# A change to a kernel

A Trainium2 kernel in Tile for eight cores. Each change is traced through the code before it is run; then its result is given, and at the end why.

## The inputs

From the reference program:

~~~python
kernel_name = 'mk_flamingo_gated_d1_seqx_r4_7ec5dc'
~~~

The reference program's inputs, by name, type and shape, before any split over the cores:

~~~text
x: bfloat16 [32, 112, 256]
ctx_512: bfloat16 [32, 375, 128]
g_xattn: bfloat16 [1]
g_ffn: bfloat16 [1]
L0_xattn_Wq: bfloat16 [256, 256]
L0_xattn_bq: bfloat16 [256]
L0_xattn_Wk: bfloat16 [128, 256]
L0_xattn_bk: bfloat16 [256]
L0_xattn_Wv: bfloat16 [128, 256]
L0_xattn_bv: bfloat16 [256]
L0_xattn_Wo: bfloat16 [256, 256]
L0_xattn_bo: bfloat16 [256]
L0_ffn_Wg: bfloat16 [256, 8]
L0_ffn_W1: bfloat16 [8, 256, 1024]
L0_ffn_b1: bfloat16 [8, 1024]
L0_ffn_W2: bfloat16 [8, 1024, 256]
L0_ffn_b2: bfloat16 [8, 256]
~~~

## The kernel

This version passes the check below.

~~~python
import numpy as np
import ml_dtypes
import concourse.bass as bass
from concourse import mybir
dt = mybir.dt
AF = mybir.ActivationFunctionType
ALU = mybir.AluOpType
AX = mybir.AxisListType
BF, F32 = dt.bfloat16, dt.float32
ALL = ("core_a", "core_b", "hbm")
NB, LQ, LK, DM, DI, NH, DK = 4, 112, 375, 256, 128, 16, 16
KC = 125
NTOK, CAP, FF = 3584, 896, 1024
ROUNDS = 5
BIG = 8192.0
def input_shard_spec():
    return {
        "x": (ALL, None, None),
        "ctx_512": (ALL, None, None),
        "L0_ffn_W1": (ALL, None, None),
        "L0_ffn_b1": (ALL, None),
        "L0_ffn_W2": (ALL, None, None),
        "L0_ffn_b2": (ALL, None),
    }
def _tables():
    p = np.arange(128)
    bf = np.zeros((128, 704), np.float32)
    bf[:, 0:128] = np.eye(128)
    bf[:, 128:256] = np.arange(128)[None, :]
    bf[:, 256:384] = 1.0
    lt = (p[:, None] % 16 == 0) & (p[:, None] // 16 < p[None, :] // 16)
    bf[:, 384:512] = lt
    rowid = np.zeros((128, 32), np.int64)
    for b in range(4):
        for r in range(8):
            rowid[:, b * 8 + r] = r * 448 + np.minimum(p, 111) * 4 + b
    bf[:, 512:544] = rowid // 64
    bf[:, 544:576] = rowid % 64
    bf[:, 576:592] = (p[:, None] % 16) == np.arange(16)[None, :]
    bf[:, 592:599] = np.arange(7)[None, :]
    f = np.zeros((128, 160), np.float32)
    f[:, 0:128] = np.eye(128)
    f[:, 128] = (p // 16) % 2 == 0
    f[:, 129] = (p // 16) % 2 == 1
    f[:, 130] = 224.0 * (p // 16) + BIG - 1.0
    for k in range(ROUNDS):
        f[:, 132 + k] = 2.0 / 17.0 ** (k + 1)
        f[:, 140 + k] = (p % 16 + 1) * 2.0 / 17.0 ** (k + 1)
    for m in range(4):
        bf[:, 608 + m] = (p // 16) % 4 == m
    return bf.astype(ml_dtypes.bfloat16), f
def kernel(tc, ins, outs):
    nc = tc.nc
    v, a, g, t, sp = nc.vector, nc.scalar, nc.gpsimd, nc.tensor, nc.sync
    tb_np, tf_np = _tables()
    tb_d = nc.inline_tensor(tb_np, name="tabb")
    tf_d = nc.inline_tensor(tf_np, name="tabf")
    Hall = nc.dram_tensor("h_all", [NTOK, DM], BF)
    Dd = nc.dram_tensor("d_own", [NTOK, DM], BF)
    Hv = Hall[:, :].rearrange("(r p b) f -> r p b f", r=8, p=LQ)
    Dv = Dd[:, :].rearrange("(s p b) f -> s p b f", s=8, p=LQ)
    RG = [list(range(8))]
    with tc.sbuf_pool(name="sb", bufs=1) as sb, tc.psum_pool(name="ps", bufs=1) as ps:
        def S(shape, dtype, name, bufs=1):
            return sb.tile(shape, dtype, name=name, tag=name, bufs=bufs)
        def W(shape, dtype, name):
            return ps.tile(shape, dtype, name=name, tag="w", bufs=3)
        def W2(shape, dtype, name):
            return ps.tile(shape, dtype, name=name, tag="po", bufs=1)
        x_sb = S([LQ, NB, DM], BF, "x_sb")
        ctx = S([KC, 12, DI], BF, "ctx")
        wk = S([128, DM], BF, "wk")
        wv = S([128, DM], BF, "wv")
        wq = S([128, 2, DM], BF, "wq")
        wo = S([128, 2, DM], BF, "wo")
        tb = S([128, 704], BF, "tb")
        tf = S([128, 160], F32, "tf")
        wg = S([128, 2, 8], BF, "wg")
        bqc = S([128, 2], BF, "bqc")
        bvc = S([128, 2], BF, "bvc")
        bor = S([1, DM], BF, "bor")
        gg = S([128, 2], BF, "gg")
        w1 = S([128, 2, FF], BF, "w1")
        w2 = S([128, 8, DM], BF, "w2")
        b1c = S([128, 8], BF, "b1c")
        b2r = S([1, DM], BF, "b2r")
        zt = S([128, 1792], BF, "zt")
        vpad = S([KC, 12, NH, 32], BF, "vpad")
        eps = S([LQ, 1], F32, "eps")
        half = S([LQ, 1], F32, "half")
        ctx_v = ins["ctx_512"][:, :, :].rearrange("b (c p) d -> p (b c) d", p=KC)
        x_v = ins["x"][:, :, :].rearrange("b p d -> p b d")
        sp.dma_start(x_sb[:, 0:1, :], x_v[:, 0:1, :])
        a.dma_start(ctx[:, 0:3, :], ctx_v[:, 0:3, :])
        sp.dma_start(tb[:, 0:128], tb_d[:, 0:128])
        a.dma_start(tb[:, 608:612], tb_d[:, 608:612])
        a.dma_start(wk[:], ins["L0_xattn_Wk"][:, :])
        a.dma_start(ctx[:, 3:12, :], ctx_v[:, 3:12, :])
        sp.dma_start(wq[:], ins["L0_xattn_Wq"][:, :].rearrange("(c p) n -> p c n", p=128))
        g.dma_start(bqc[:], ins["L0_xattn_bq"][:].rearrange("(c p) -> p c", p=128))
        sp.dma_start(tf[:], tf_d[:, :])
        sp.dma_start(x_sb[:, 1:4, :], x_v[:, 1:4, :])
        sp.dma_start(wv[:], ins["L0_xattn_Wv"][:, :])
        sp.dma_start(bvc[:], ins["L0_xattn_bv"][:].rearrange("(c p) -> p c", p=128))
        sp.dma_start(wo[:], ins["L0_xattn_Wo"][:, :].rearrange("(c p) n -> p c n", p=128))
        sp.dma_start(bor[:], ins["L0_xattn_bo"][:].rearrange("(o n) -> o n", o=1))
        sp.dma_start(gg[:, 0:1], ins["g_xattn"][:].rearrange("(o n) -> o n", o=1).broadcast_to([128, 1]))
        sp.dma_start(gg[:, 1:2], ins["g_ffn"][:].rearrange("(o n) -> o n", o=1).broadcast_to([128, 1]))
        sp.dma_start(tb[:, 128:608], tb_d[:, 128:608])
        sp.dma_start(wg[:], ins["L0_ffn_Wg"][:, :].rearrange("(c p) n -> p c n", p=128))
        ident, iota128 = tb[:, 0:128], tb[:, 128:256]
        onesm, ltri = tb[:, 256:384], tb[:, 384:512]
        thi, tlo = tb[:, 512:544], tb[:, 544:576]
        maskj, iota7 = tb[:, 576:592], tb[:, 592:599]
        identf = tf[:, 0:128]
        fin = S([LQ, NB, 8, DM], BF, "fin")
        L = S([128, NB, LQ], F32, "L")
        Lr = S([128, NB * LQ], F32, "Lr")
        Rcv = S([LQ, NB, 8, DM], BF, "Rcv")
        wu = S([128, 512], BF, "wu")
        v.memset(wu[:], 0.5)
        cm = tc.collective(replica_groups=RG, shared_outs=[Hall[:, :], Lr[:], Rcv[:], fin[:]], sems=13)
        with cm as cc:
            s_h, s_l, s_d, s_f = cc.sems[0:4], cc.sems[4], cc.sems[5:9], cc.sems[9:13]
            xn = S([LQ, NB, DM], BF, "xn")
            xnT = S([128, 2, NB, LQ], BF, "xnT")
            qp = S([128, 2, 4, NB, LQ], BF, "qp")
            q0 = S([128, 2, NB, LQ], BF, "q0")
            bq2 = S([128, 2], F32, "bq2")
            bqm = S([128, 4], F32, "bqm")
            msk = S([128, 4], F32, "msk")
            ctxT = S([128, 12, KC], BF, "ctxT")
            kT = S([128, 2, 12, KC], BF, "kT")
            x1 = S([LQ, NB, DM], F32, "x1")
            hrow = S([LQ, NB, DM], BF, "hrow")
            hT = S([128, 2, NB, LQ], BF, "hT")
            bo2 = S([1, DM], BF, "bo2")
            bo3 = S([LQ, DM], F32, "bo3")
            xb = S([LQ, NB, DM], F32, "xb")
            ones1 = onesm[0:1, 0:128]
            wgr = S([128, 2, 8, 16], BF, "wgr")
            tg = S([128, 2], F32, "tg")
            b12 = S([128, 8], F32, "b12")
            wgc = S([128, 2, 1], BF, "wgc")
            wgs = S([128, 1], BF, "wgs")
            rr = S([128, 1], F32, "rr")
            lo = S([128, 1], F32, "lo")
            stp = S([128, ROUNDS], F32, "stp")
            jst = S([128, ROUNDS], F32, "jst")
            def stats_v(src):
                st = S([LQ, 6], F32, "lnst", 4)
                mv = S([LQ, 2], F32, "lnmv", 4)
                v.bn_stats(st[:], src)
                v.bn_aggr(mv[:], st[:])
                return mv
            def stats_a(mv):
                rs = S([LQ, 1], F32, "lnrs", 4)
                a.activation(rs[:], mv[:, 1:2], AF.Ln, bias=eps[:])
                a.activation(rs[:], rs[:], AF.Exp, scale=-0.5)
                return mv, rs
            def stats_g(mv):
                rs = S([LQ, 1], F32, "lnrs", 4)
                g.tensor_scalar(rs[:], mv[:, 1:2], 1e-5, None, ALU.add)
                g.tensor_tensor(rs[:], rs[:], half[:], ALU.pow)
                return mv, rs
            def lnapply(eng, src, dst, mr):
                eng.tensor_scalar(dst, src, mr[0][:, 0:1], mr[1][:], ALU.subtract, ALU.mult)
            def x_tr(b):
                pt = W([128, 2, LQ], BF, "ptx")
                for c in range(2):
                    t.transpose(pt[:, c, :], xn[:, b, 128 * c : 128 * c + 128], ident[:LQ, :LQ])
                v.tensor_copy(xnT[:, :, b, :], pt[:])
            def q_mm(b0, b1, hh, eng):
                n = (b1 - b0) * LQ
                pq = W([128, n], F32, "pq")
                for c in range(2):
                    t.matmul(pq[:], wq[:, c, 128 * hh : 128 * hh + 128], xnT[:, c, b0:b1].rearrange("p b i -> p (b i)"), start=c == 0, stop=c == 1)
                dst = q0[:, hh, b0:b1].rearrange("p b i -> p (b i)")
                if eng is a:
                    a.activation(dst, pq[:], AF.Identity, bias=bq2[:, hh : hh + 1])
                else:
                    v.tensor_scalar(dst, pq[:], bq2[:, hh : hh + 1], None, ALU.add)
            def q_mask(b0, b1, hh, eng=g):
                n = b1 - b0
                eng.tensor_tensor(
                    qp[:, hh, :, b0:b1].rearrange("p m b i -> p m (b i)"),
                    q0[:, hh, b0:b1].rearrange("p b i -> p (b i)").unsqueeze(1).broadcast_to([128, 4, n * LQ]),
                    tb[:, 608:612].unsqueeze(2).broadcast_to([128, 4, n * LQ]),
                    ALU.mult,
                )
            def warm(k, n=256, late=False):
                wt = W([128, 512], F32, "wt") if late else ps.tile([128, 512], F32, name="wt", tag="st", bufs=2)
                for _ in range(k):
                    t.matmul(wt[:, 0:n], wu[:, 0:128], wu[:, 0:n], start=True, stop=True)
            def ctx_tr(b, eng):
                pt = W([128, 3, 128], BF, "ptc")
                for c in range(3):
                    t.transpose(pt[:, c, :KC], ctx[:, 3 * b + c, :], ident[:KC, :KC])
                if eng is a:
                    a.activation(ctxT[:, 3 * b : 3 * b + 3, :], pt[:, :, :KC], AF.Copy)
                else:
                    v.tensor_copy(ctxT[:, 3 * b : 3 * b + 3, :], pt[:, :, :KC])
            def k_proj(b, hh, eng):
                pk = W([128, 3 * KC], F32, "pk")
                t.matmul(pk[:], wk[:, 128 * hh : 128 * hh + 128], ctxT[:, 3 * b : 3 * b + 3, :].rearrange("p c k -> p (c k)"), start=True, stop=True)
                dst = kT[:, hh, 3 * b : 3 * b + 3, :].rearrange("p c k -> p (c k)")
                if eng is a:
                    a.activation(dst, pk[:], AF.Copy)
                else:
                    v.tensor_copy(dst, pk[:])
            def v_proj(b, c):
                pv = W([KC, DM], F32, "pv")
                t.matmul(pv[:], ctxT[:, 3 * b + c, :], wv[:], start=True, stop=True)
                v.tensor_copy(vpad[:, 3 * b + c, :, 0:DK], pv[:].rearrange("p (h d) -> p h d", h=NH))
            sts, pTs, pos_ = {}, {}, {}
            def scores(s):
                b, c, hh = s // 6, s % 6 // 2, s % 2
                st = ps.tile([KC, 2, 512], F32, name="st", tag="st", bufs=2)
                sts[s] = st
                for j in range(2):
                    r0 = 64 * j
                    t.matmul(
                        st[:, j, 0:448].rearrange("p (a i) -> p a i", a=4),
                        kT[r0 : r0 + 64, hh, 3 * b + c, :],
                        qp[r0 : r0 + 64, hh, :, b, :],
                        start=True,
                        stop=True,
                        tile_position=(r0, 0),
                    )
            def expo(s):
                pT = S([KC, 2, 448], BF, "pT", 4)
                pTs[s] = pT
                a.activation(pT[:], sts[s][:, :, 0:448], AF.Exp, scale=0.25)
            def pv_mm(s):
                b, c, hh = s // 6, s % 6 // 2, s % 2
                if s % 6 == 0:
                    pos_[b] = W2([128, 4, LQ], F32, "po")
                po = pos_[b]
                for jj in range(2):
                    G = 2 * hh + jj
                    for j in range(4):
                        t.matmul(
                            po[32 * j : 32 * j + 32, G, :],
                            vpad[:, 3 * b + c, 4 * G + j, :],
                            pTs[s][:, jj, 112 * j : 112 * j + 112],
                            start=s % 6 == 0 and jj == 0,
                            stop=s % 6 == 5 and jj == 1,
                            tile_position=(0, 32 * j),
                        )
            fs = {}
            def f_oT(b):
                oT = S([128, 4, LQ], BF, "oT", 2)
                v.tensor_copy(oT[:], pos_[b][:])
                fs[b, "oT"] = oT
            def f_at(b):
                oT = fs[b, "oT"]
                pn = W([LQ, 4, 4, 32], BF, "pn")
                for G in range(4):
                    t.transpose(pn[:, G].rearrange("p j d -> p (j d)"), oT[:, G, :], ident)
                rc = S([LQ, 16], F32, "rc", 2)
                pn2 = pn[:].rearrange("p g j d -> p (g j) d")
                v.reciprocal(rc[:], pn2[:, :, DK])
                at = S([LQ, NH, DK], BF, "at", 2)
                v.tensor_tensor(at[:], pn2[:, :, 0:DK], rc[:].unsqueeze(2).broadcast_to([LQ, NH, DK]), ALU.mult)
                fs[b, "at"] = at
            def f_aT(b):
                at = fs[b, "at"]
                pa = W([128, 2, LQ], BF, "pa")
                for c in range(2):
                    t.transpose(pa[:, c, :], at[:].rearrange("p h d -> p (h d)")[:, 128 * c : 128 * c + 128], ident[:LQ, :LQ])
                aT = S([128, 2, LQ], BF, "aT", 2)
                v.tensor_copy(aT[:], pa[:])
                fs[b, "aT"] = aT
            def f_x1(b):
                aT = fs[b, "aT"]
                py = W([LQ, DM], F32, "py")
                for c in range(2):
                    t.matmul(py[:], aT[:, c, :], wo[:, c, :], start=c == 0, stop=c == 1)
                v.scalar_tensor_tensor(x1[:, b, :], py[:], tg[:LQ, 0:1], xb[:, b, :], ALU.mult, ALU.add)
            def f_st(b):
                fs[b, "mv"] = stats_v(x1[:, b, :])
            def f_ln(b):
                mr = (stats_a if b >= NB - 2 else stats_g)(fs[b, "mv"])
                lnapply(v, x1[:, b, :], hrow[:, b, :], mr)
                i_h.append(cc.remote_dma_broadcast_einops(Hv[:, :, b], hrow[:, b], remote_sem=s_h[b], repeat="R p f -> S R p f", exact_deps=True))
            i_h = []
            def f_hT(b):
                ph = W([128, 2, LQ], BF, "ph")
                for c in range(2):
                    t.transpose(ph[:, c, :], hrow[:, b, 128 * c : 128 * c + 128], ident[:LQ, :LQ])
                v.tensor_copy(hT[:, :, b, :], ph[:])
            def f_L(b):
                pl = W([128, LQ], F32, "pl")
                for c in range(2):
                    t.matmul(pl[:], wgr[:, c].rearrange("p e j -> p (e j)"), hT[:, c, b, :], start=c == 0, stop=c == 1)
                v.tensor_copy(L[:, b, :], pl[:])
            def tg1():
                v.tensor_scalar(tg[:], gg[:], 2.0, 60.0, ALU.mult, ALU.min)
            def tg2():
                a.activation(tg[:], tg[:], AF.Exp)
                v.tensor_scalar(tg[:], tg[:], 1.0, None, ALU.add)
                v.reciprocal(tg[:], tg[:])
                g.tensor_scalar(tg[:], tg[:], -2.0, 1.0, ALU.mult, ALU.add)
            def bo2f():
                pb = W([1, DM], F32, "pb")
                for c in range(2):
                    t.matmul(pb[:], bvc[:, c : c + 1], wo[:, c, :], start=c == 0, stop=c == 1)
                v.tensor_tensor(bo2[:], pb[:], bor[:], ALU.add)
            def bo3f():
                pb = W([LQ, DM], F32, "pb3")
                t.matmul(pb[:], ones1[:, :LQ], bo2[:], start=True, stop=True)
                v.tensor_scalar(bo3[:], pb[:], tg[:LQ, 0:1], None, ALU.mult)
            def xbf():
                for b in range(NB):
                    g.tensor_tensor(xb[:, b], x_sb[:, b, :], bo3[:], ALU.add)
            def misc2a():
                pid = g.partition_id()
                g.tensor_copy(wgc[:], wg[:, :, bass.ds(pid, 1)])
                wg2 = S([128, 2], F32, "wg2")
                g.tensor_tensor(wg2[:], wgc[:].rearrange("p c o -> p (c o)"), wgc[:].rearrange("p c o -> p (c o)"), ALU.mult)
                g.tensor_tensor(wgs[:], wg2[:, 0:1], wg2[:, 1:2], ALU.add)
            def misc2b():
                pw = W([128, 1], F32, "pw")
                t.matmul(pw[:], onesm, wgs[:], start=True, stop=True)
                v.tensor_scalar(rr[:], pw[:], 1e-20, 16.3 * 16.3, ALU.add, ALU.mult)
                a.activation(rr[:], rr[:], AF.Ln)
                a.activation(rr[:], rr[:], AF.Exp, scale=0.5)
                g.tensor_scalar(lo[:], rr[:], -1.0, None, ALU.mult)
                g.tensor_scalar(stp[:], tf[:, 132 : 132 + ROUNDS], rr[:], None, ALU.mult)
                g.tensor_scalar(jst[:], tf[:, 140 : 140 + ROUNDS], rr[:], None, ALU.mult)
            ET = mybir.EngineType
            with tc.manual_schedule(engines={ET.PE, ET.Activation, ET.DVE, ET.Pool}):
                g.memset(eps[:], 1e-5)
                g.memset(half[:], -0.5)
                a.preload_act_table_set("natural_log_exp_and_others")
                v.memset(vpad[:, 0:3], 0.0)
                v.memset(vpad[:, 0:3, :, DK : DK + 1], 1.0)
                warm(7, 512)
                v.tensor_copy(bq2[:], bqc[:])
                g.tensor_copy(msk[:], tb[:, 608:612])
                g.tensor_tensor(bqm[:], bqc[:, 1:2].broadcast_to([128, 4]), tb[:, 608:612], ALU.mult)
                mrs = [stats_a(stats_v(x_sb[:, 0, :]))]
                g.memset(vpad[:, 3:12, :, DK:32], 0.0)
                ctx_tr(0, a)
                warm(1)
                lnapply(v, x_sb[:, 0, :], xn[:, 0, :], mrs[0])
                x_tr(0)
                k_proj(0, 0, a)
                warm(2)
                q_mm(0, 1, 0, v)
                pq = W([128, LQ], F32, "pq")
                for c in range(2):
                    t.matmul(pq[:], wq[:, c, 128:256], xnT[:, c, 0, :], start=c == 0, stop=c == 1)
                q_mask(0, 1, 0, v)
                k_proj(0, 1, v)
                warm(3)
                for m in range(4):
                    a.activation(qp[:, 1, m, 0], pq[:], AF.Identity, bias=bqm[:, m : m + 1], scale=msk[:, m : m + 1])
                mrs.append(stats_g(stats_v(x_sb[:, 1, :])))
                g.memset(vpad[:, 3:12, :, DK : DK + 1], 1.0)
                ctx_tr(1, v)
                warm(4)
                scores(0)
                v_proj(0, 0)
                lnapply(v, x_sb[:, 1, :], xn[:, 1, :], mrs[1])
                scores(1)
                F = [[] for _ in range(34)]
                F[0] = [lambda: mrs.append(stats_g(stats_v(x_sb[:, 2, :])))]
                F[1] = [lambda: x_tr(1), lambda: k_proj(1, 0, v), lambda: v_proj(0, 1), lambda: mrs.append(stats_g(stats_v(x_sb[:, 3, :]))), tg1]
                F[3] = [lambda: q_mm(1, 2, 0, v), lambda: q_mm(1, 2, 1, v), lambda: q_mask(1, 2, 1), lambda: q_mask(1, 2, 0, v), lambda: k_proj(1, 1, v), lambda: lnapply(g, x_sb[:, 2, :], xn[:, 2, :], mrs[2]), tg2]
                F[4] = [lambda: lnapply(g, x_sb[:, 3, :], xn[:, 3, :], mrs[3])]
                F[5] = [lambda: v_proj(0, 2), lambda: v_proj(1, 0), bo2f, lambda: ctx_tr(2, v), lambda: x_tr(2)]
                F[7] = [lambda: q_mm(2, 3, 0, v), lambda: q_mm(2, 3, 1, v), lambda: q_mask(2, 3, 0), lambda: q_mask(2, 3, 1), lambda: x_tr(3)]
                F[13] = [lambda: q_mm(3, 4, 0, v), lambda: q_mm(3, 4, 1, v), lambda: q_mask(3, 4, 0), lambda: q_mask(3, 4, 1)]
                F[6] = [bo3f]
                F[9] = [xbf, lambda: g.tensor_copy(wgr[:], wg[:].unsqueeze(3).broadcast_to([128, 2, 8, 16]))]
                F[15] = [misc2a]
                for b in range(1, 5):
                    s0 = 6 * b
                    F[s0] = [lambda b=b: f_oT(b - 1)] + F[s0]
                    qs = F[s0 + 1]
                    F[s0 + 1] = []
                    if b < 4:
                        F[s0 + 1] += [lambda b=b: v_proj(b, 1)]
                    if b < 3:
                        F[s0 + 1] += [lambda b=b: k_proj(b + 1, 0, v)]
                    F[s0 + 1] += [lambda b=b: f_at(b - 1)] + qs
                    F[s0 + 3] += [lambda b=b: f_aT(b - 1)]
                    F[s0 + 5] += [lambda b=b: f_x1(b - 1)]
                    F[s0 + (6 if b == 3 else 5)] += [lambda b=b: f_st(b - 1)]
                    if b > 1:
                        F[s0 + 1] += [lambda b=b: f_ln(b - 2)]
                        F[s0 + 3] += [lambda b=b: f_hT(b - 2)]
                        F[s0 + 5] += [lambda b=b: f_L(b - 2)]
                    if b < 4:
                        F[s0 + 3] += [lambda b=b: v_proj(b, 2)]
                    if b < 3:
                        F[s0 + 3] += [lambda b=b: k_proj(b + 1, 1, v)]
                        F[s0 + 5] += [lambda b=b: v_proj(b + 1, 0)]
                    if b == 1:
                        F[s0 + 5] += [lambda b=b: ctx_tr(b + 2, v)]
                F[29] += [lambda: f_ln(3)]
                F[30] += [lambda: f_hT(3), lambda: f_L(3), misc2b]
                F[16] += [lambda: v.tensor_copy(b12[:], b1c[:])]
                for s in range(34):
                    if s < 24:
                        expo(s)
                    if s >= 1 and s + 1 < 24:
                        scores(s + 1)
                    if s % 2 == 0 and 2 <= s <= 24:
                        pv_mm(s - 2)
                        pv_mm(s - 1)
                    for f in F[s]:
                        f()
                    if s == 7:
                        g.memset(zt[:], 0.0)
                        for i in range(4):
                            sp.dma_start(Dd[896 * i : 896 * (i + 1), :].rearrange("(p r) f -> p (r f)", p=128), zt[:])
                        sp.dma_start(b1c[:], ins["L0_ffn_b1"][0, :].rearrange("(c p) -> p c", p=128))
                        sp.dma_start(w1[:], ins["L0_ffn_W1"][0, :, :].rearrange("(c p) n -> p c n", p=128))
                        sp.dma_start(w2[:], ins["L0_ffn_W2"][0, :, :].rearrange("(c p) n -> p c n", p=128))
                        sp.dma_start(b2r[:], ins["L0_ffn_b2"][:, :])
            for b in range(NB):
                cc.wait_inc(s_h[b], i_h[b], acquire=[Hall[:, :]])
            il = cc.remote_dma_broadcast_einops(Lr[:], L[:].rearrange("p b i -> p (b i)"), remote_sem=s_l, rearrange="R (S p) f -> S (R p) f")
            cc.wait_inc(s_l, il, acquire=[Lr[:]])
            junk = S([128, 448], BF, "junk")
            j16 = S([128, 16], BF, "j16")
            for k in range(ROUNDS):
                thr = S([128, 1], F32, "thr", 2)
                cnt = S([128, 1], F32, "cnt", 2)
                cmj = S([128, 16], BF, "cmj", 2)
                m = S([128, 1], F32, "m", 2)
                v.tensor_tensor(thr[:], lo[:], jst[:, k : k + 1], ALU.add)
                v.tensor_scalar(junk[:], Lr[:], thr[:], -224.0, ALU.is_ge, ALU.add, accum_out=cnt[:])
                v.tensor_scalar(cmj[:], maskj, cnt[:], None, ALU.mult)
                pc = W([128, 16], F32, "pc")
                t.matmul(pc[:], onesm, cmj[:], start=True, stop=True)
                v.tensor_scalar(j16[:], pc[:], -896.0, 0.0, ALU.is_ge, ALU.add, accum_out=m[:])
                lo2 = S([128, 1], F32, "lo2", 2)
                v.scalar_tensor_tensor(lo2[:], m[:], stp[:, k : k + 1], lo[:], ALU.mult, ALU.add)
                lo = lo2
            mask = S([128, 448], F32, "mask")
            cnt = S([128, 1], F32, "cnt", 2)
            v.tensor_scalar(mask[:], Lr[:], lo[:], -224.0, ALU.is_ge, ALU.add, accum_out=cnt[:])
            cb = S([128, 1], BF, "cb")
            v.tensor_copy(cb[:], cnt[:])
            po_ = W([128, 1], F32, "po_")
            t.matmul(po_[:], ltri, cb[:], start=True, stop=True)
            off = S([128, 1], F32, "off")
            v.tensor_tensor(off[:], po_[:], tf[:, 130:131], ALU.add)
            onesf = S([128, 448], BF, "onesf")
            g.memset(onesf[:], 1.0)
            cs = S([128, 448], F32, "cs")
            v.tensor_tensor_scan(cs[:], onesf[:], mask[:], off[:], ALU.mult, ALU.add)
            pos = S([128, NB, LQ], F32, "pos")
            v.scalar_tensor_tensor(pos[:].rearrange("p b i -> p (b i)"), mask[:], -BIG, cs[:], ALU.mult, ALU.add)
            pp = W([LQ, NB, 8, 16], F32, "pp")
            for b in range(NB):
                t.transpose(pp[:, b].rearrange("p r j -> p (r j)"), pos[:, b, :], identf)
            posi = S([LQ, 32], dt.int32, "posi")
            v.tensor_copy(posi[:].rearrange("p (b r) -> p b r", b=NB), pp[:, :, :, 0])
            hii = S([LQ, 32], dt.int32, "hii")
            loi = S([LQ, 32], dt.int32, "loi")
            v.tensor_scalar(hii[:], posi[:], 7, None, ALU.logical_shift_right)
            v.tensor_scalar(loi[:], posi[:], 127, None, ALU.bitwise_and)
            hif = S([LQ, 32], BF, "hif")
            lof = S([LQ, 32], F32, "lof")
            v.tensor_copy(hif[:], hii[:])
            v.tensor_copy(lof[:], loi[:])
            bm = S([LQ, 32, 7], BF, "bm")
            v.tensor_tensor(bm[:], hif[:].unsqueeze(2).broadcast_to([LQ, 32, 7]), iota7[:LQ].unsqueeze(1).broadcast_to([LQ, 32, 7]), ALU.is_equal)
            b14 = S([LQ, 32, 2, 7], BF, "b14")
            v.tensor_tensor(b14[:, :, 0, :], bm[:], thi[:LQ].unsqueeze(2).broadcast_to([LQ, 32, 7]), ALU.mult)
            v.tensor_tensor(b14[:, :, 1, :], bm[:], tlo[:LQ].unsqueeze(2).broadcast_to([LQ, 32, 7]), ALU.mult)
            pi = W2([128, 2, 7], F32, "pi")
            for c in range(32):
                ac = S([LQ, 128], BF, "ac", 8)
                v.tensor_scalar(ac[:], iota128[:LQ], lof[:, c : c + 1], None, ALU.is_equal)
                t.matmul(pi[:].rearrange("p a k -> p (a k)"), ac[:], b14[:, c].rearrange("p a k -> p (a k)"), start=c == 0, stop=c == 31)
            il_ = S([128, 7], F32, "il_")
            v.tensor_copy(il_[:], pi[:, 1, :])
            idx = S([128, 7], dt.uint32, "idx")
            v.scalar_tensor_tensor(idx[:], pi[:, 0, :], 64.0, il_[:], ALU.mult, ALU.add)
            yg = S([128, 7, DM], BF, "yg")
            for k in range(7):
                g.indirect_dma_start(yg[:, k, :], None, Hall[:, :], bass.IndirectOffsetOnAxis(ap=idx[:, k : k + 1], axis=0))
            xT = S([128, 2, CAP], BF, "xT")
            gt = S([128, 7], F32, "gt")
            groups = [(0, 2), (2, 4), (4, 7)]
            scat = []
            for k0, k1 in groups:
                N = 128 * (k1 - k0)
                pg = W2([128, 4], F32, "pg")
                for k in range(k0, k1):
                    pt = W([128, 2, 128], BF, "ptg")
                    for c in range(2):
                        t.transpose(pt[:, c, :], yg[:, k, 128 * c : 128 * c + 128], ident)
                    v.tensor_copy(xT[:, :, 128 * k : 128 * k + 128], pt[:])
                    for c in range(2):
                        t.matmul(pg[:, k - k0 : k - k0 + 1], xT[:, c, 128 * k : 128 * k + 128], wgc[:, c, :], start=c == 0, stop=c == 1)
                hid = S([128, 8, 384], BF, "hid", 2)
                for f2 in range(4):
                    pf = ps.tile([128, 2, 512], F32, name="pf", tag="st", bufs=2)
                    for ff in range(2):
                        f = 2 * f2 + ff
                        for c in range(2):
                            t.matmul(pf[:, ff, 0:N], w1[:, c, 128 * f : 128 * f + 128], xT[:, c, 128 * k0 : 128 * k1], start=c == 0, stop=c == 1)
                        a.activation(hid[:, f, 0:N], pf[:, ff, 0:N], AF.Gelu, bias=b12[:, f : f + 1])
                a.activation(gt[:, k0:k1], pg[:, 0 : k1 - k0], AF.Tanh, scale=0.5)
                v.tensor_scalar(gt[:, k0:k1], gt[:, k0:k1], 0.5, 0.5, ALU.mult, ALU.add)
                v.tensor_scalar(gt[:, k0:k1], gt[:, k0:k1], tg[:, 1:2], None, ALU.mult)
                for k in range(k0, k1):
                    py = W([128, DM], F32, "py2")
                    for f in range(8):
                        t.matmul(py[:], hid[:, f, 128 * (k - k0) : 128 * (k - k0) + 128], w2[:, f, :], start=f == 0, stop=False)
                    t.matmul(py[:], ones1, b2r[:], start=False, stop=True)
                    ys = S([128, DM], BF, "ys", 4)
                    v.tensor_scalar(ys[:], py[:], gt[:, k : k + 1], None, ALU.mult)
                    sc = g.indirect_dma_start(Dd[:, :], bass.IndirectOffsetOnAxis(ap=idx[:, k : k + 1], axis=0), ys[:], None)
                    for o in scat:
                        tc.declare_no_dep(sc.ins, o.ins, reason="scatter rows are disjoint")
                    scat.append(sc)
            for b in range(NB):
                i3 = cc.remote_dma_broadcast_einops(Rcv[:, b], Dv[:, :, b], remote_sem=s_d[b], rearrange="R S p f -> S p R f")
                cc.wait_inc(s_d[b], i3, acquire=[Rcv[:, b]])
            res = S([LQ, NB, DM], BF, "res")
            for b in range(NB):
                pr = W([LQ, DM], F32, "pr")
                for r in range(8):
                    t.matmul(pr[:], ident[:LQ, :LQ], Rcv[:, b, r, :], start=r == 0, stop=r == 7)
                v.tensor_tensor(res[:, b, :], pr[:], x1[:, b, :], ALU.add)
                i5 = cc.remote_dma_broadcast_einops(fin[:, b], res[:, b], remote_sem=s_f[b], repeat="R p f -> S p R f")
                cc.wait_inc(s_f[b], i5, acquire=[fin[:, b]])
                ov = outs[0][:, :, :].rearrange("(r b) p f -> p b r f", r=8)
                sp.dma_start(ov[:, b], fin[:, b])
~~~

## The check

Each version is built for the chip and then run in the instruction-level simulator with its race detector on. The run must end, and the outputs must be finite and agree with the reference within bounds. A version can fail by a data race, a semaphore race, a deadlock, NaN or inf, wrong values, a read of memory that it has not written, or a refusal by the build. The simulator fills memory that was never written with NaN and refuses most reads of bytes that still belong to an earlier tile. Tile gives a tile its slot at its first write; tiles of one tag take their slots in the order in which the code first writes them, while other ready work may be reordered; a deadlock over slots is found when the kernel is built.

## Change 1, to the kernel above

~~~diff
--- before.py
+++ after.py
@@ -278,10 +278,10 @@
                     t.matmul(py[:], aT[:, c, :], wo[:, c, :], start=c == 0, stop=c == 1)
                 v.scalar_tensor_tensor(x1[:, b, :], py[:], tg[:LQ, 0:1], xb[:, b, :], ALU.mult, ALU.add)
             def f_st(b):
-                fs[b, "mv"] = stats_v(x1[:, b, :])
+                mv = stats_v(x1[:, b, :])
+                fs[b, "mr"] = (stats_a if b >= NB - 2 else stats_g)(mv)
             def f_ln(b):
-                mr = (stats_a if b >= NB - 2 else stats_g)(fs[b, "mv"])
-                lnapply(v, x1[:, b, :], hrow[:, b, :], mr)
+                lnapply(v, x1[:, b, :], hrow[:, b, :], fs[b, "mr"])
                 i_h.append(cc.remote_dma_broadcast_einops(Hv[:, :, b], hrow[:, b], remote_sem=s_h[b], repeat="R p f -> S R p f", exact_deps=True))
             i_h = []
             def f_hT(b):
@@ -310,9 +310,8 @@
                 pb = W([LQ, DM], F32, "pb3")
                 t.matmul(pb[:], ones1[:, :LQ], bo2[:], start=True, stop=True)
                 v.tensor_scalar(bo3[:], pb[:], tg[:LQ, 0:1], None, ALU.mult)
-            def xbf():
-                for b in range(NB):
-                    g.tensor_tensor(xb[:, b], x_sb[:, b, :], bo3[:], ALU.add)
+            def xbf(b):
+                g.tensor_tensor(xb[:, b], x_sb[:, b, :], bo3[:], ALU.add)
             def misc2a():
                 pid = g.partition_id()
                 g.tensor_copy(wgc[:], wg[:, :, bass.ds(pid, 1)])
@@ -332,6 +331,8 @@
             with tc.manual_schedule(engines={ET.PE, ET.Activation, ET.DVE, ET.Pool}):
                 g.memset(eps[:], 1e-5)
                 g.memset(half[:], -0.5)
+                g.memset(zt[:], 0.0)
+                g.memset(vpad[:, 3:12, :, DK:32], 0.0)
                 a.preload_act_table_set("natural_log_exp_and_others")
                 v.memset(vpad[:, 0:3], 0.0)
                 v.memset(vpad[:, 0:3, :, DK : DK + 1], 1.0)
@@ -340,7 +341,6 @@
                 g.tensor_copy(msk[:], tb[:, 608:612])
                 g.tensor_tensor(bqm[:], bqc[:, 1:2].broadcast_to([128, 4]), tb[:, 608:612], ALU.mult)
                 mrs = [stats_a(stats_v(x_sb[:, 0, :]))]
-                g.memset(vpad[:, 3:12, :, DK:32], 0.0)
                 ctx_tr(0, a)
                 warm(1)
                 lnapply(v, x_sb[:, 0, :], xn[:, 0, :], mrs[0])
@@ -369,11 +369,15 @@
                 F[1] = [lambda: x_tr(1), lambda: k_proj(1, 0, v), lambda: v_proj(0, 1), lambda: mrs.append(stats_g(stats_v(x_sb[:, 3, :]))), tg1]
                 F[3] = [lambda: q_mm(1, 2, 0, v), lambda: q_mm(1, 2, 1, v), lambda: q_mask(1, 2, 1), lambda: q_mask(1, 2, 0, v), lambda: k_proj(1, 1, v), lambda: lnapply(g, x_sb[:, 2, :], xn[:, 2, :], mrs[2]), tg2]
                 F[4] = [lambda: lnapply(g, x_sb[:, 3, :], xn[:, 3, :], mrs[3])]
-                F[5] = [lambda: v_proj(0, 2), lambda: v_proj(1, 0), bo2f, lambda: ctx_tr(2, v), lambda: x_tr(2)]
+                F[5] = [lambda: v_proj(0, 2), lambda: v_proj(1, 0), bo2f, lambda: ctx_tr(2, v)]
+                F[6] += [lambda: x_tr(2)]
                 F[7] = [lambda: q_mm(2, 3, 0, v), lambda: q_mm(2, 3, 1, v), lambda: q_mask(2, 3, 0), lambda: q_mask(2, 3, 1), lambda: x_tr(3)]
                 F[13] = [lambda: q_mm(3, 4, 0, v), lambda: q_mm(3, 4, 1, v), lambda: q_mask(3, 4, 0), lambda: q_mask(3, 4, 1)]
                 F[6] = [bo3f]
-                F[9] = [xbf, lambda: g.tensor_copy(wgr[:], wg[:].unsqueeze(3).broadcast_to([128, 2, 8, 16]))]
+                F[8] = [lambda: xbf(0)]
+                F[10] = [lambda: xbf(1)]
+                F[16] = [lambda: xbf(2), lambda: xbf(3)]
+                F[9] = [lambda: g.tensor_copy(wgr[:], wg[:].unsqueeze(3).broadcast_to([128, 2, 8, 16]))]
                 F[15] = [misc2a]
                 for b in range(1, 5):
                     s0 = 6 * b
@@ -413,7 +417,6 @@
                     for f in F[s]:
                         f()
                     if s == 7:
-                        g.memset(zt[:], 0.0)
                         for i in range(4):
                             sp.dma_start(Dd[896 * i : 896 * (i + 1), :].rearrange("(p r) f -> p (r f)", p=128), zt[:])
                         sp.dma_start(b1c[:], ins["L0_ffn_b1"][0, :].rearrange("(c p) -> p c", p=128))
~~~

### Trace

1. The diff, hunk by hunk.
- `f_st`/`f_ln`: the `stats_a`/`stats_g` call moves from `f_ln` to `f_st`, and the key `"mv"` becomes `"mr"`. This touches tags `lnst`, `lnmv`, `lnrs` (4 slots each), `x1` and `hrow`.
- `xbf` becomes `xbf(b)`, one batch per call, touching `xb`, `x_sb` and `bo3`.
- `g.memset(zt[:], 0.0)` and `g.memset(vpad[:, 3:12, :, DK:32], 0.0)` are issued first on Pool, after `eps` and `half`.
- The old `vpad` memset after `mrs = [...]` is removed.
- The `F` lists: `x_tr(2)` leaves `F[5]`; `F[6] += [lambda: x_tr(2)]` is added; `F[8]`, `F[10]` and `F[16]` get `xbf`; `F[9]` keeps only the `wgr` copy.
- The `zt` memset at `s == 7` is removed.

2. Does any `f_ln(b)` run before `fs[b, "mr"]` exists? The loop puts `f_st(b - 1)` at `F[s0 + 5]`, or `F[s0 + 6]` for b = 3. So f_st(0) is at 11, f_st(1) at 17, f_st(2) at 24 and f_st(3) at 29. `f_ln(b - 2)` is at `F[s0 + 1]` for b = 2, 3, 4, which gives f_ln(0) at 13, f_ln(1) at 19 and f_ln(2) at 25. `F[29] += [lambda: f_ln(3)]` is appended after the loop, behind f_st(3). For b = 4, `F[24] = [f_oT(3)] + F[24]` keeps f_st(2). Every key is set before its use.

3. Can four `lnrs` slots block? Calls in order are stats 0 (ACT), 1, 2, 3 (Pool), then `x1` batches 0, 1 (Pool) and 2, 3 (ACT). The fifth first write needs the slot of the first, whose last reader is the `lnapply` of batch 0, emitted before the scores begin. The sixth needs the slot read by `lnapply` of `xn` batch 1, which is also before the scores. The seventh and eighth need the readers of `xn` batches 2 and 3, at F[3] and F[4]. All these readers precede s = 11 in each queue, so no cycle forms. The ACT `Ln` at s = 24 stands after the last `expo(23)`, and it waits on Vector work emitted earlier in the same F list. That closes.

4. Is `xb` written before `f_x1` reads it? `bo3f` sits in F[6], and `xbf(0)` at 8 precedes f_x1(0) at 11. `xbf(1)` at 10 precedes f_x1(1) at 17. `xbf(2)` and `xbf(3)` at 16 precede f_x1(2) at 23 and f_x1(3) at 29. The assignments `F[8] =`, `F[10] =` and `F[16] =` hit empty lists. The later `F[16] += [... b12 ...]` appends, so nothing is lost there. The operands are SBUF only on Pool, as the Trainium skill's PSUM page requires, since GpSimd is barred from PSUM.

5. Do the moved memsets lose an order? `zt` is [128, 1792] bf16, written once by Pool. The four `sp.dma_start(Dd[...], zt[:])` at s = 7 read it later in trace order, so Tile carries the read-after-write edge. `vpad[:, 3:12, :, DK:32]` covers columns 16..31; the later `g.memset(vpad[:, 3:12, :, DK : DK + 1], 1.0)` overwrites column 16 and is still emitted after it, with a tracked write-after-write. `v_proj` writes columns 0..15. The removed lines carry no explicit wait. Nothing is lost.

6. What do the `F` lists contain at the end? In execution order:
- `F = [[] for _ in range(34)]`, so F[6] is [].
- `F[5] = [v_proj(0, 2), v_proj(1, 0), bo2f, ctx_tr(2, v)]`, with no `x_tr(2)`.
- `F[6] += [lambda: x_tr(2)]` makes F[6] a one-entry list.
- `F[7] = [q_mm(2, 3, 0, v), q_mm(2, 3, 1, v), ..., x_tr(3)]`.
- `F[13] = [...]`.
- `F[6] = [bo3f]`: a plain assignment, not an addition.

That last line stands unchanged as a context line below the new `+=`. It rebinds F[6] to a new list, and the list holding `x_tr(2)` is dropped. For b = 1 the loop runs `F[s0] = [f_oT(0)] + F[s0]` with s0 = 6, so F[6] ends as [f_oT(0), bo3f].

7. Does another call write `xnT[:, :, 2, :]`? The only writer of `xnT` is `v.tensor_copy(xnT[:, :, b, :], pt[:])` in `x_tr`. Its calls are `x_tr(0)` in the prologue, `x_tr(1)` in F[1] and `x_tr(3)` in F[7]. `x_tr(2)` is now never invoked. The loop over b adds `v_proj`, `k_proj`, `f_*` and `ctx_tr`, and never `x_tr`. So batch 2 of `xnT` is never written.

8. Who reads it? At s = 7, after `f_oT`'s successors in that list (`v_proj(1, 1)`, `k_proj(2, 0, v)`, `f_at(0)`), the saved `qs` runs `q_mm(2, 3, 0, v)`. There `b0:b1` is 2:3 and n = 112, and the moving operand is `xnT[:, c, 2:3]`. The tile is [128, 2, 4, 112] bf16, so for c = 0 the elements are 224..335 of each partition, and for c = 1 they are 672..783. Neither range has been written. The second call with hh = 1 reads the same bytes.

9. Could those bytes hold something else? `xnT` has its own tag with bufs=1 in `sb`, and its slot is taken at the first write, by x_tr(0). No other tile shares that tag, so the bytes are unwritten memory rather than an earlier tile's remains, and the simulator holds NaN there. The matmul would spread NaN through `pq`, `q0[:, hh, 2:3]` and `qp`, to `scores(12)` onward. The root event is the read of never-written bytes, by the first `t.matmul` of `q_mm(2, 3, 0, v)`.

10. Does the missing call stall something earlier? `x_tr(2)` took one `w` slot and one Vector copy; removing it leaves a first write and its readers out together, so no waiter is orphaned. `xn[:, 2, :]` is simply written by `lnapply` on Pool and never read. No hang comes first.

11. Forecast. Steps 2 to 5 close: the split statistics, the split `xbf` and the early memsets keep their orders. Step 6 is certain on every schedule: `F[6] = [bo3f]` discards `x_tr(2)`, and at s = 7 the query projection of batch 2 reads `xnT` bytes that nothing wrote. The failure should show as a read of unwritten memory; NaN further along is the same fault seen later.

Verdict before the run: it reads memory that it has not written, or goes out of bounds (chance of passing: 2 in 100).

### Result

The version read memory that it had not written, or went out of bounds.

~~~text
concourse.bass_interp.WorkerFailure: Worker process crashed during simulation: 1 (exit code 1), 2 (exit code 1), 3 (exit code 1), 4 (exit code 1), 5 (exit code 1), 6 (exit code 1), 7 (exit code 1), 8 (exit code 1)
Worker 1 raised RuntimeError: Attempt to read data for sbuf tensor xnT_149 (id: 33) accessed memory that's uninitialized
(The other workers' errors are in this exception's `raised`, and on stderr.)
~~~

## Trying a fix

Step 6 found it: `F[6] = [bo3f]` discards the added `x_tr(2)`. The message's `xnT_149` is the `xnT` whose batch 2 `q_mm(2, 3, 0, v)` reads unwritten, on all 8 workers. Appending `bo3f` keeps both calls and the intended move to F[6].

~~~diff
--- before.py
+++ after.py
@@ -374,5 +374,5 @@
                 F[7] = [lambda: q_mm(2, 3, 0, v), lambda: q_mm(2, 3, 1, v), lambda: q_mask(2, 3, 0), lambda: q_mask(2, 3, 1), lambda: x_tr(3)]
                 F[13] = [lambda: q_mm(3, 4, 0, v), lambda: q_mm(3, 4, 1, v), lambda: q_mask(3, 4, 0), lambda: q_mask(3, 4, 1)]
-                F[6] = [bo3f]
+                F[6] += [bo3f]
                 F[8] = [lambda: xbf(0)]
                 F[10] = [lambda: xbf(1)]
~~~

F[6] becomes `f_oT(0)`, `x_tr(2)`, `bo3f`. The transposes follow the Pool `lnapply` of batch 2 at F[3] and precede `q_mm(2, 3, 0, v)` at s = 7. The other new assignments, F[8], F[10] and F[16], replace empty lists. The restored call adds one `w` tile among three slots, and the Vector copy behind it frees that tile. The remaining risk is an unseen second fault after the first stop; it looks small. Chance of passing: 96 in 100.

The patched version passed the check.

The pass confirms that keeping both entries in F[6] removes the uninitialized read; it tests no hunk of the change alone, and the patched version was not run on a chip. This is a cure: it adds no wait and gives up no part of the change. By the code, placing `F[6] = [bo3f]` above the `+=` would also serve (not run). The message prints the read of worker 1 alone; that the other seven met the same read follows from the code, which issues these calls alike on every core.

## Why change 1 failed

The deciding rule is Python list rebinding, which the code shows: a plain assignment to a list slot drops whatever an earlier `+=` put there. In the passing kernel `F[6] = [bo3f]` was harmless, because `x_tr(2)` stood in `F[5]`. The check's text supplies the ban on unwritten reads. A chip would be harmed: by the code, batch 2's queries would be computed from whatever SBUF held (not run).

The trace in hindsight. The forecast was right, and step 6 decided it by following the `F` assignments in execution order; steps 7 and 8 tied the lost call to its reader. One slip is in step 8: "`f_oT`'s successors in that list" misplaces `f_oT(0)`, which is in `F[6]`, while the calls named with it are in `F[7]`; the outcome is unaffected. Another is in step 3: the `lnapply` of `xn` batch 1 is not "before the scores", since the code emits `scores(0)` ahead of it and `scores(1)` after it; it still precedes s = 11, so the step's conclusion holds. The result settles step 9's question: the tool reports the bytes as uninitialized, not as another tile's. It also bears out step 10, as no stall came first. The orders closed in steps 2 to 5 also stand in the patched version, which passed.

To carry over. When a change appends a call to a schedule slot with `+=`, check every later plain assignment to the same slot, and confirm that each buffer slice still has a writer that is actually invoked before its first read.
